# A change to a kernel

A Trainium2 kernel in raw Bass. Each change is traced through the code before it is run; then its result is given, and at the end why.

## The inputs

The reference program's inputs, by name, type and shape:

~~~text
x: float32 [2, 2048, 512]
ctx_1024: float32 [2, 77, 512]
g_xattn: float32 [1]
g_ffn: float32 [1]
L0_xattn_w_q: float32 [512, 512]
L0_xattn_w_k: float32 [512, 512]
L0_xattn_w_v: float32 [512, 512]
L0_xattn_w_o: float32 [512, 512]
L0_ffn_W_fc: float32 [2048, 512]
L0_ffn_ln_w: float32 [2048]
L0_ffn_ln_b: float32 [2048]
L0_ffn_W_proj: float32 [512, 2048]
~~~

## The kernel

This version passes the check below. Parts that the changes do not touch are left out, as marked.

~~~python
import concourse.bass as bass
from concourse import mybir
from contextlib import ExitStack
P = 128
B, T, D = 2, 2048, 512
S = 77
NH, HD = 16, 32
HF = 2048
DB = D // P
HB = HF // P
NP = T // P
HS = NH * S
# ... lines 13 to 15 left out
NCHUNK = 16
CW = 2 * HF * D // P // NCHUNK
GT = 4
NG = 2 * NP // GT
AHEAD = 3
# ... lines 21 to 37 left out
def build(nc, x, ctx_t, wq_t, wk_t, wv_t, wo_t, w_ffn, lnw, lnb, gates, out):
    f32, f16, bf16 = mybir.dt.float32, mybir.dt.float16, mybir.dt.bfloat16
# ... lines 40 to 42 left out
    ds = bass.ds
    x_v = x.rearrange("b (i p) d -> p i b d", p=P)
    out_v = out.rearrange("b (i p) d -> p i b d", p=P)
    blocks = "(k p) n -> p k n"
    keep = ExitStack()
    with keep:
        def sb(stack, name, shape, dt=f32):
            return stack.enter_context(nc.sbuf_tensor(name, shape, dt))
        def bank(stack, name, n=1):
            return stack.enter_context(nc.psum_tensor(name, [P, n * 512], f32))
        def sem(name):
            return keep.enter_context(nc.semaphore(name))
        xs = sb(keep, "xs", [P, NP, 2, D])
        wt = sb(keep, "wt", [P, NCHUNK, CW], f16)
        wfc = wt[:, 0:8, :].rearrange("p (k a) n -> p k (a n)", k=DB)
        wpr = wt[:, 8:16, :].rearrange("p k (a n) -> p (k a) n", a=2)
        ident = sb(keep, "ident", [P, P])
        ones = sb(keep, "ones", [P, P])
# ... lines 61 to 67 left out
        xn = sb(keep, "xn", [P, 2, D])
        st = sb(keep, "st", [P, 2, 6])
        mv = sb(keep, "mv", [P, 2, 2])
        ve = sb(keep, "ve", [P, 2])
        rs = sb(keep, "rs", [P, 2])
        less_mean = sb(keep, "less_mean", [P, 2])
        shift = sb(keep, "shift", [P, 2])
        NT = 2 * NP
        xs_tiles = xs[:].rearrange("p i s d -> p (i s) d")
        g_xn = sb(keep, "g_xn", [P, GT, D])
        g_st = sb(keep, "g_st", [P, GT, 6])
        g_mv = sb(keep, "g_mv", [P, GT, 2])
        g_ve = sb(keep, "g_ve", [P, GT])
        g_xt = sb(keep, "g_xt", [P, 2, DB, GT * P], f16)
        g_rs = sb(keep, "g_rs", [P, GT])
        aseq, ve_ready, rs_ready, xn_ready, shift_ready = (sem("a_" + n) for n in (
# ... lines 84 to 91 stand in the diff
            last.then_inc(aseq, 1)
            nc.vector.wait_ge(aseq, 2 * i + 1)
            nc.vector.memset(pad[:], 0.0)
            for s in range(2):
                last = nc.vector.bn_aggr(mv[:, s, :], st[:, s, :])
            last.then_inc(aseq, 1)
            if for_pool:
                return
            nc.vector.wait_ge(aseq, 2 * i + 2)
            nc.vector.tensor_scalar(ve[:], mv[:, :, 1], LN_EPS, X_SCALE ** -2, ALU.add, ALU.mult).then_inc(ve_ready, 1)
        def scale_x(i):
            nc.vector.wait_ge(rs_ready, i + 1)
            for s in range(2):
                nc.vector.tensor_scalar(xn[:, s, :], xs[:, ds(i, 1), s, :].rearrange("p a n -> p (a n)"),
                                        mv[:, s, 0:1], rs[:, s:s + 1], ALU.subtract, ALU.mult).then_inc(xn_ready, 1)
        def norm_group(g, tiles=range(GT), rest=True):
            for tt in tiles:
                last = nc.vector.bn_stats(g_st[:, tt, :], xs_tiles[:, ds(GT * g + tt, 1), :].rearrange("p a n -> p (a n)"))
# ... lines 110 to 124 stand in the diff
        wsc = sb(keep, "wsc", [P, HB])
        parts = sb(keep, "parts", [P, HB, 6], bf16)
        rest = sb(keep, "rest", [P, 2, HB])
        neg_half = sb(keep, "neg_half", [P, 8])
        ones_h = sb(keep, "ones_h", [P, 1], f16)
        att = ExitStack()
        with att:
            wq = sb(att, "wq", [P, 2, DB, D], f16)
# ... lines 133 to 141 stand in the diff
            osc = sb(att, "osc", [P, 1])
            psum = att.enter_context(nc.psum_tensor("psum", [P, 8 * 512], f32))
            sc_ps = psum[:, 0:3 * 512]
            T0, T1, T2, Q, O = (psum[:, 512 * n:512 * (n + 1)] for n in range(3, 8))
            x_in, xt_prod, xt_hi, xt_ready, q_prod, q_hi, q_ready, sc_prod = (sem("a_" + n) for n in (
                "x_in", "xt_product", "xt_hi", "xt_ready", "q_product", "q_hi", "q_ready", "scores_product"))
            ax_hi, ax_lo = sem("a_x_hi"), sem("a_x_lo")
            ax_turned = [sem("a_x_turned0"), sem("a_x_turned1")]
            wraw = wt[:].rearrange("p k n -> p (k n)").bitcast(f32).rearrange("p (w k n) -> p w k n", w=4, k=DB)
            wq_r, wk_r, wv_r, wo_r = (wraw[:, n] for n in range(4))
            def transpose_x(i, s, to):
                nc.tensor.wait_ge(xn_ready, 2 * i + s + 1)
# ... lines 154 to 156 left out
            def project_q(i, half, par, to, turned=False):
                if turned:
                    for s in range(2):
                        nc.tensor.wait_ge(ax_turned[s], 16 * i - 16)
                else:
                    nc.tensor.wait_ge(xt_ready, 2 * i + 2)
# ... lines 163 to 184 left out
            def x_high(i, s, bank_):
                nc.scalar.wait_ge(xt_prod, 2 * i + s + 1)
                nc.scalar.copy(xts[i][:, 0, :, s * P:(s + 1) * P],
                               bank_[:, :].rearrange("p (k n) -> p k n", k=DB)).then_inc(xt_hi, 1)
            def x_low(i, s, bank_):
                nc.vector.wait_ge(xt_hi, 2 * i + s + 1)
                nc.vector.tensor_tensor(xts[i][:, 1, :, s * P:(s + 1) * P], bank_[:, :].rearrange("p (k n) -> p k n", k=DB),
                                        xts[i][:, 0, :, s * P:(s + 1) * P], ALU.subtract).then_inc(xt_ready, 1)
            def q_high(i, half, par, bank_):
                nc.scalar.wait_ge(q_prod, 2 * i + half + 1)
                nc.scalar.mul(qs[par][:, 0, 2 * half:2 * half + 2, :],
                              bank_[:, :].rearrange("p (t n) -> p t n", t=2), Q_SHIFT).then_inc(q_hi, 1)
            def q_low(i, half, par, bank_):
                nc.vector.wait_ge(q_hi, 2 * i + half + 1)
                nc.vector.scalar_tensor_tensor(qs[par][:, 1, 2 * half:2 * half + 2, :].rearrange("p t n -> p (t n)"),
                                               bank_[:, :], Q_SHIFT,
                                               qs[par][:, 0, 2 * half:2 * half + 2, :].rearrange("p t n -> p (t n)"),
                                               ALU.mult, ALU.subtract).then_inc(q_ready, 1)
            def scale_x_on_act(i, s):
# ... lines 204 to 211 stand in the diff
            with tmp:
                cx = sb(tmp, "cx", [P, DB, 2 * S])
                vs = sb(tmp, "vs", [P, 2, 2, NH, VW], f16)
                spread = sb(tmp, "spread", [P, 3, NJ * P], f16)
# ... lines 216 to 227 left out
                s_wq, s_wo, s_wk, s_wv, s_cx, s_small, s_x0 = (sem(n) for n in (
                    "wq_loaded", "wo_loaded", "wk_loaded", "wv_loaded", "ctx_loaded", "small_loaded", "x0_loaded"))
                (ident_made, spread_zero, spread_made, kd_zero, vs_zero, vs_ones, max_q, max_o, max_k, max_v,
                 k_prod, v_prod, rows_prod, rows_read_a, rows_read_v, qseq, oseq, kseq, vseq, pseq, sc_q, sc_k, sc_v,
                 mx_zero, wq_hi, wq_split, k_scaled, kd_hi, kd_lo, vs_hi, vs_lo, th_done, mx_row, top_found, top_spread) = (
                    sem("s_" + n) for n in (
# ... lines 234 to 246 left out
                with nc.Block() as block:
                    @block.sync
                    def _(sp):
                        sp.dma_start(cx[:], ctx_t.rearrange(blocks, p=P)).then_inc(s_cx, 16)
                        sp.dma_start(wk_r, wk_t.rearrange(blocks, p=P)).then_inc(s_wk, 16)
                        sp.dma_start(wq_r, wq_t.rearrange(blocks, p=P)).then_inc(s_wq, 16)
                        sp.dma_start(xs[:, 0], x_v[:, 0]).then_inc(s_x0, 16)
                        sp.dma_start(wv_r, wv_t.rearrange(blocks, p=P)).then_inc(s_wv, 16)
                        sp.dma_start(wo_r, wo_t.rearrange(blocks, p=P)).then_inc(s_wo, 16)
                        sp.dma_start(lnw_s[:], lnw).then_inc(s_small, 16)
                        sp.dma_start(lnb_s[:], lnb).then_inc(s_small, 16)
# ... lines 258 to 263 stand in the diff
                        g.memset(ident[:], 0.0)
                        g.memset(ones[:], 1.0)
                        g.memset(neg_half[:], -0.5)
# ... lines 267 to 274 left out
                        def rstd(i):
                            pool.wait_ge(ve_ready, i + 1)
                            g.tensor_tensor(rs[:], ve[:], neg_half[:, 0:2], ALU.pow).then_inc(rs_ready, 1)
# ... lines 278 to 293 left out
                    def _(pe):
                        mm = nc.tensor.matmul
# ... lines 296 to 349 left out
                    def _(act):
# ... lines 351 to 370 left out
                        a.activation(vs[0:S, 0, :, :, 0:HD], v_ps.rearrange("p b (h c) -> p b h c", c=HD), ACT.Copy,
                                     scale=sc[0:S, 4:5]).then_inc(vs_hi, 1)
# ... lines 373 to 381 left out
                    def _(dve):
# ... lines 383 to 450 left out
                        for n, (part, b, half) in enumerate(ROWS):
                            if n == 5:
                                dve.wait_ge(x_in, 16)
# ... lines 454 to 465 left out
            run = ExitStack()
            with run:
                pr = sb(run, "pr", [P, 2, NJ * P])
                mxs = sb(run, "mxs", [P, 2, NH])
                pt = sb(run, "pt", [P, 2, 2, NJ * P], f16)
                rc = sb(run, "rc", [P, 2, NH])
                o = sb(run, "o", [P, 2, D])
                ot = sb(run, "ot", [P, 2, 2, DB, P], f16)
# ... lines 474 to 491 stand in the diff
                 expd, pt_prod, pt_hi, pt_ready, pv_prod, rcp, normed, ot_prod, ot_hi, ot_ready, o_prod, x_done, x_added,
                 wo_hi, wo_lo, abs_done, asum_done, g_prod, tseq, thr_made, w_cmp, w_done, pr_zero) = (sem("a_" + n) for n in (
                    "maxima", "scores_shifted", "exp_done", "pt_product", "pt_hi", "pt_ready",
                    "pv_product", "rcp_done", "o_normed", "ot_product", "ot_hi", "ot_ready", "o_product", "x_done", "x_added",
                    "wo_hi", "wo_lo", "abs_done", "abs_sums_added", "gamma_product", "threshold_seq", "thresholds_made", "w_compared", "w_done", "pr_zeroed"))
                w_in, wf_in = ([sem(f"a_{n}{k}") for k in range(2)] for n in ("w_in", "wf_in"))
                with nc.Block() as block:
                    @block.sync
                    def _(sp):
                        def load_x(i):
                            sp.dma_start(xs[:, i:i + 1], x_v[:, i:i + 1]).then_inc(x_in, 16)
                        def load_sum(c):
                            if c == 1:
                                sp.wait_ge(wo_lo, 1)
                            if c >= 2:
                                sp.wait_ge(abs_done, c - 1)
                            sp.dma_start(wf[:, 2 + c % 2], w_ffn[2 * c:2 * c + 2].rearrange("c p n -> p c n")).then_inc(wf_in[c % 2], 16)
                        def load_chunk(c):
                            if c >= 2:
                                sp.wait_ge(w_done, c - 1)
# ... lines 512 to 530 stand in the diff
                                sp.wait_ge(x_in, 16 * i + 48)
                                load_x(i + 5)
                            if i:
                                for c in range(sum(CHUNKS[0:i - 1]), sum(CHUNKS[0:i])):
# ... lines 535 to 539 left out
                    def _(pool):
                        g = nc.gpsimd
                        def rstd(i):
                            pool.wait_ge(aseq, 2 * i + 2)
                            pool.wait_ge(ax_hi, 2 * i - 4)
                            g.tensor_scalar(less_mean[:], mv[:, :, 0], -1.0, None, ALU.mult)
                            g.tensor_scalar(ve[:], mv[:, :, 1], LN_EPS, X_SCALE ** -2, ALU.add, ALU.mult).then_inc(ve_ready, 1)
                            pool.wait_ge(ve_ready, i + 1)
                            g.tensor_tensor(rs[:], ve[:], neg_half[:, 0:2], ALU.pow).then_inc(rs_ready, 1)
                            pool.wait_ge(rs_ready, i + 1)
                            g.tensor_tensor(shift[:], less_mean[:], rs[:], ALU.mult).then_inc(shift_ready, 1)
                        def x_low(i):
                            for s in range(2):
                                pool.wait_ge(ax_hi, 2 * i - 4 + s + 1)
                                g.tensor_tensor(axh[:, s, 1, :], xn[:, s, :], axh[:, s, 0, :], ALU.subtract).then_inc(ax_lo, 1)
                        def add_branch(n):
                            pool.wait_ge(x_done, n + 1)
# ... lines 557 to 567 stand in the diff
                            g.tensor_scalar(wb[:], wc[c % 2][:], thr[:, 1, w:w + 1], None, ALU.is_lt).then_inc(w_cmp, 1)
                            pool.wait_ge(w_cmp, c + 1)
                            g.tensor_tensor(wt[:, c, :], wt[:, c, :], wb[:], ALU.subtract).then_inc(w_done, 1)
                        def weight_pieces():
# ... lines 572 to 577 left out
                            g.tensor_tensor(rest[:, 1, :], lnb_s[:], parts[:, :, 3], ALU.subtract).then_inc(fseq, 1)
                            pool.wait_ge(fseq, 3)
                            g.tensor_copy(parts[:, :, 1], rest[:, 0, :])
                            g.tensor_copy(parts[:, :, 4], rest[:, 1, :]).then_inc(fseq, 1)
                            pool.wait_ge(fseq, 4)
                            g.tensor_tensor(parts[:, :, 2], rest[:, 0, :], parts[:, :, 1], ALU.subtract)
                            g.tensor_tensor(parts[:, :, 5], rest[:, 1, :], parts[:, :, 4], ALU.subtract).then_inc(pieces, 1)
                        pool.wait_ge(wo_hi, 1)
# ... lines 586 to 601 stand in the diff
                            if i >= 2:
                                add_branch(2 * i - 3)
                            for c in chunks[1:]:
# ... lines 605 to 610 left out
                    def _(pe):
                        mm = nc.tensor.matmul
# ... lines 613 to 645 left out
                        def project_o(n, s, to=O, products=range(3)):
                            pe.wait_ge(ot_ready, n + 1)
                            for m in products:
                                a, b = QKV_ORDER[m]
                                for k in range(DB):
                                    last = mm(to[:, :], ot[:, s, a, k, :], wo[:, b, k, :],
# ... lines 652 to 664 stand in the diff
                        def half(i, s, par, n=None, gamma=None):
                            n = 2 * i + s
                            known = n if isinstance(n, int) else 4
                            if known:
                                pe.wait_ge(shifted, n)
                                scores(i, s, par, sc_ps)
                            if gamma is not None:
                                pe.wait_ge(q_ready, n + 2)
                                gamma_sums(gamma)
                            if known == 3:
                                pe.wait_ge(wo_lo, 1)
                            if known >= 3:
                                project_o(n - 3, 1 - s)
                            if known >= 1:
                                transpose_p(n - 1, 1 - s)
                            pe.wait_ge(q_ready, n + 2)
                            if gamma is not None:
                                pe.wait_ge(thr_made, gamma + 1)
                            project_q(i + 1, s, 1 - par, Q, turned=(known >= 2))
                            if known >= 2:
                                transpose_o(n - 2, s)
                            if known >= 1:
                                weigh_v(n - 1, 1 - s)
                        def last_half(s):
                            n = NL - 1 + s
                            pe.wait_ge(shifted, n)
# ... lines 691 to 703 stand in the diff
                                    half(2 * m + PW + 1 + k, s, (PW + 1 + k) % 2)
                        for i in range(PW + 1 + 2 * TURNS, NP - 1):
                            half(i, 0, i % 2)
                            half(i, 1, i % 2)
                        last_half(0)
                        last_half(1)
# ... lines 710 to 717 stand in the diff
                        project_o(NL - 1, 0, products=(1, 2))
                        project_o(NL, 1, to=O_LAST)
                    @block.scalar
                    def _(act):
                        a = nc.scalar
                        def exp(n, s):
                            act.wait_ge(shifted, n + 1)
                            a.activation(pr[:, s, 0:HS], pr[:, s, 0:HS], ACT.Exp, scale=esc[:]).then_inc(expd, 1)
# ... lines 726 to 732 left out
                        def o_out(n, s, known):
                            act.wait_ge(o_prod, n + 1)
# ... lines 735 to 743 stand in the diff
                        def half(i, s, par, norm_ahead=True, sums=False):
                            n = 2 * i + s
                            known = n if isinstance(n, int) else 8
                            if known >= 3:
                                o_out(n - 3, 1 - s, known - 3)
                            if known >= 1:
                                p_high(n - 1, 1 - s)
                            exp(n, s)
                            q_high(i + 1, s, 1 - par, Q)
                            if known >= 2:
                                o_high(n - 2, s)
                            if norm_ahead:
                                scale_x_on_act(i + AHEAD, s)
                            if sums:
                                abs_sum(n)
                        def last_half(s):
                            n = NL - 1 + s
# ... lines 761 to 767 stand in the diff
                            a.copy(axh[:, s, 0, :], xn[:, s, :]).then_inc(ax_hi, 1)
                        for i in range(PW + 1):
                            half(i, 0, i % 2, sums=(i < PW))
                            half(i, 1, i % 2, sums=(i < PW))
                        with act.Fori(0, TURNS) as m:
                            for k in range(2):
# ... lines 774 to 789 stand in the diff
                        def shift_scores(tile, s, banks=sc_ps):
                            n = 2 * tile
                            grids = (banks[:, 0:1024].rearrange("p (k n) -> p k n", k=2)[:, :, 0:SIDE * S].rearrange(
# ... lines 793 to 803 left out
                            v.tensor_tensor(shifted_to[1], grids[1], tops[1].unsqueeze(2).broadcast_to([P, HPB, S]),
                                            ALU.subtract).then_inc(shifted, 1)
                        def p_low(n, s):
                            for c, (j0, j1) in enumerate(PT_BLOCKS):
                                dve.wait_ge(pt_hi, 3 * n + c + 1)
                                v.scalar_tensor_tensor(pt[:, s, 1, P * j0:P * j1], P_BANKS[c][:, 0:P * (j1 - j0)], P_SCALE,
                                                       pt[:, s, 0, P * j0:P * j1], ALU.mult, ALU.subtract).then_inc(pt_ready, 1)
# ... lines 811 to 818 left out
                        def o_low(n, s, at=O):
                            dve.wait_ge(ot_hi, n + 1)
                            v.scalar_tensor_tensor(ot[:, s, 1].rearrange("p k n -> p (k n)"), at[:, :], W_SCALE,
                                                   ot[:, s, 0].rearrange("p k n -> p (k n)"),
                                                   ALU.mult, ALU.subtract).then_inc(ot_ready, 1)
                        def add_branch(n, s, at):
# ... lines 825 to 834 stand in the diff
                        def thresholds(w):
                            dve.wait_ge(g_prod, w + 1)
                            v.tensor_scalar(thr[:, 0, w:w + 1], Q[:, 0:1], 1.0 / (HF * D), GAMMA_EPS, ALU.mult, ALU.add).then_inc(tseq, 1)
                            dve.wait_ge(tseq, 2 * w + 1)
                            v.tensor_scalar(thr[:, 1, w:w + 1], thr[:, 0, w:w + 1], -0.5, None, ALU.mult).then_inc(tseq, 1)
                            dve.wait_ge(tseq, 2 * w + 2)
# ... lines 841 to 849 stand in the diff
                                dve.wait_ge(aseq, 2 * j + 1)
                                v.memset(pad[:], 0.0)
                                for k in range(2):
                                    last = v.bn_aggr(mv[:, k, :], st[:, k, :])
                                last.then_inc(aseq, 1)
                        def half(i, s, par, stats, gamma=None):
                            n = 2 * i + s
                            known = n if isinstance(n, int) else 4
                            if gamma is not None:
                                add_sums(gamma)
# ... lines 860 to 866 stand in the diff
                            if known >= 2:
# ... lines 868 to 906 stand in the diff
                        o_low(NL, 1, at=OT_LAST)
                        norm_group(1, (2, 3))
                        add_branch(NL - 1, 0, O)
                        add_branch(NL, 1, O_LAST)
        ffn = ExitStack()
        with ffn:
            GR = 8
            NZ = 2
            DQ = HB // GT
            LEAD = 6
# ... lines 917 to 929 left out
            grs = sb(ffn, "grs", [P, GT])
            gr = sb(ffn, "gr", [P, GT])
            t1 = sb(ffn, "t1", [P, GT, D])
            s12_half = t1[:, 2:4, :].bitcast(f16).rearrange("p a (k n) -> p a k n", k=2)
# ... lines 934 to 948 stand in the diff
            stored = [sem("f_stored0"), sem("f_stored1")]
            last_stored = sem("f_last_stored")
# ... lines 951 to 954 left out
            with nc.Block() as block:
                @block.sync
                def _(sp):
                    def turn(g, tt):
                        n = GT * (g - 1) + tt + 1
                        if tt == 0 and g > 1:
                            sp.wait_ge(z_prod, HB * (g - 1))
                        sp.wait_ge(xh_ready, n)
                        sp.dma_start_transpose(g_xts[g % 2][:, 0, :, tt * P:(tt + 1) * P], xh[:, 0, tt % 2, :]).then_inc(x_turned[tt % 2], 16)
                        sp.wait_ge(xl_ready, n)
                        sp.dma_start_transpose(g_xts[g % 2][:, 1, :, tt * P:(tt + 1) * P], xh[:, 1, tt % 2, :]).then_inc(x_turned[tt % 2], 16)
                    def store(g, tt):
                        sp.wait_ge(ob_ready, GT * g + tt + 1)
# ... lines 968 to 975 left out
                    for tt in range(GT):
                        sp.wait_ge(ob_ready, GT * (NG - 1) + tt + 1)
                        sp.dma_start(out_v[:, NP - 2 + tt // 2:NP - 1 + tt // 2, tt % 2, :], t1[:, tt:tt + 1, :]).then_inc(last_stored, 16)
                    for k in range(2):
                        sp.wait_ge(stored[k], 16 * (NT - GT) // 2)
                    sp.wait_ge(last_stored, 16 * GT)
                @block.gpsimd
                def _(pool):
# ... lines 984 to 986 left out
                    g_.affine_select(out=pick[:, 0, :], in_=pick[:, 0, :], compare_op=ALU.is_ge, fill=0.0, base=2,
                                     pattern=[[0, P]], channel_multiplier=-1)
# ... lines 989 to 995 stand in the diff
                            pool.wait_ge(c_done, 1)
                            pool.wait_ge(g_xn_ready, GT * g + GT)
                        tile = xs_tiles[:, ds(GT * g + tt, 1), :].rearrange("p a n -> p (a n)")
                        g_.tensor_tensor(tile, tile, cb[:], ALU.add).then_inc(x_biased, 1)
                    def group(g, norm_ahead=True):
# ... lines 1001 to 1005 left out
                        pool.wait_ge(ge_ready, g + 1)
                        g_.tensor_tensor(grs[:], ge[:], neg_half[:, 0:GT], ALU.pow).then_inc(grs_ready, 1)
# ... lines 1008 to 1012 left out
                def _(pe):
                    mm = nc.tensor.matmul
# ... lines 1015 to 1033 left out
                    def token_sums(g, first):
# ... lines 1035 to 1044 left out
                        last.then_inc(st_prod, 1)
                    def column_sums():
                        pe.wait_ge(pieces, 1)
                        for h in range(HB):
                            last = mm(XB[0:6, :], parts[:, h, :], wpr[:, h, :], start=(h == 0), stop=(h == HB - 1))
                        last.then_inc(c6, 1)
                    def spread_sums():
                        pe.wait_ge(c6_out, 1)
                        pe.wait_ge(picked, 2)
                        mm(SB[:, :], pick[:, 0, :], colsum, start=True, stop=True)
# ... lines 1055 to 1068 stand in the diff
                            if h < HB:
                                up(g, par, h, first)
                            if first and n == 0:
# ... lines 1072 to 1078 left out
                def _(act):
                    a_ = nc.scalar
                    def x_high(g, tt, first):
                        act.wait_ge(g_xn_ready, GT * g + tt + 1)
                        if not (first and tt < 2):
                            act.wait_ge(x_turned[tt % 2], 16 * GT * (g - 1) + 32 * (tt // 2))
                        a_.copy(xh[:, 0, tt % 2, :], g_xn[:, tt, :]).then_inc(xh_ready, 1)
                    def gelu(g, h, first):
                        act.wait_ge(z_prod, HB * g + h + 1)
                        if not (first and h < GR):
                            act.wait_ge(s1_done, HB * g + h - GR + 1)
# ... lines 1090 to 1117 left out
                def _(dve):
                    v = nc.vector
                    def x_low(g, tt):
                        dve.wait_ge(xh_ready, GT * (g - 1) + tt + 1)
                        v.tensor_tensor(xh[:, 1, tt % 2, :], g_xn[:, tt, :], xh[:, 0, tt % 2, :], ALU.subtract).then_inc(xl_ready, 1)
# ... lines 1123 to 1254 left out
~~~

## The check

Each version is built for the chip and then run in the instruction-level simulator with its race detector on. The run must end, and the outputs must be finite and agree with the reference within bounds. A version can fail by a data race, a semaphore race, a deadlock, NaN or inf, wrong values, a read of memory that it has not written, or a refusal by the build. The simulator fills memory that was never written with NaN and refuses most reads of bytes that still belong to an earlier tile.

## Change 1, to the kernel above

~~~diff
--- before.py
+++ after.py
@@ -84,8 +84,9 @@
             "ln_seq", "ve_ready", "rs_ready", "xn_ready", "shift_ready"))
         s_x1 = sem("x1_loaded")
         pieces, fseq = sem("f_pieces_made"), sem("f_dve_seq")
-        gseq, g_ve_ready, g_rs_ready, g_xn_ready, g_xt_prod, g_xt_hi, g_xt_ready = (sem("f_" + n) for n in (
-            "ln_seq", "ve_ready", "rs_ready", "xn_ready", "xt_product", "xt_hi", "xt_ready"))
+        gseq, g_ve_ready, g_rs_ready, g_xn_ready, z_prod = (sem("f_" + n) for n in (
+            "ln_seq", "ve_ready", "rs_ready", "xn_ready", "z_product"))
+        Z_BANKS = (6, 0)
         def norm_x(i, for_pool=False):
             for s in range(2):
                 last = nc.vector.bn_stats(st[:, s, :], xs[:, ds(i, 1), s, :].rearrange("p a n -> p (a n)"))
@@ -110,15 +111,15 @@
             if not rest:
                 return
             last.then_inc(gseq, 1)
-            nc.vector.wait_ge(gseq, 2 * g + 1)
+            nc.vector.wait_ge(gseq, 2 * g - 1)
             nc.vector.memset(pad[:], 0.0)
             for tt in range(GT):
                 last = nc.vector.bn_aggr(g_mv[:, tt, :], g_st[:, tt, :])
             last.then_inc(gseq, 1)
-            nc.vector.wait_ge(gseq, 2 * g + 2)
+            nc.vector.wait_ge(gseq, 2 * g)
             nc.vector.tensor_scalar(g_ve[:], g_mv[:, :, 1], LN_EPS, X_SCALE ** -2, ALU.add, ALU.mult).then_inc(g_ve_ready, 1)
         def scale_group(g, tiles=range(GT)):
-            nc.vector.wait_ge(g_rs_ready, g + 1)
+            nc.vector.wait_ge(g_rs_ready, g)
             for tt in tiles:
                 nc.vector.tensor_scalar(g_xn[:, tt, :], xs_tiles[:, ds(GT * g + tt, 1), :].rearrange("p a n -> p (a n)"),
                                         g_mv[:, tt, 0:1], g_rs[:, tt:tt + 1], ALU.subtract, ALU.mult).then_inc(g_xn_ready, 1)
@@ -133,9 +134,10 @@
             wo = sb(att, "wo", [P, 2, DB, D], f16)
             kd = sb(att, "kd", [P, 2, 2, HS], f16)
             vd = sb(att, "vd", [P, 2, 2, NJ, 3 * VW], f16)
-            lent = g_xt[:].rearrange("p a k n -> p (a k n)").rearrange("p (b a k n) -> p b a k n", b=2, a=2, k=DB)
-            xts = (lent[:, 0], sb(att, "xt", [P, 2, DB, 2 * P], f16)[:])
-            qs = (lent[:, 1], sb(att, "q", [P, 2, DB, 2 * P], f16)[:])
+            lent_x = g_xt[:, 0].rearrange("p k n -> p (k n)").rearrange("p (a k n) -> p a k n", a=2, k=DB)
+            lent_q = g_xn[:, 0:2].rearrange("p t n -> p (t n)").bitcast(f16).rearrange("p (a k n) -> p a k n", a=2, k=DB)
+            xts = (lent_x, sb(att, "xt", [P, 2, DB, 2 * P], f16)[:])
+            qs = (lent_q, sb(att, "q", [P, 2, DB, 2 * P], f16)[:])
             axh = sb(att, "axh", [P, 2, 2, D], f16)
             esc = sb(att, "esc", [P, 1])
             sc = sb(att, "sc", [P, 8])
@@ -204,8 +206,11 @@
                 nc.scalar.wait_ge(shift_ready, i - AHEAD + 1)
                 nc.scalar.wait_ge(ax_lo, 2 * i - 5 + s)
                 nc.scalar.wait_ge(ax_turned[s], 16 * i - 32)
-                tile = xs[:, ds(i, 1), s, :].rearrange("p a n -> p (a n)")
-                nc.scalar.activation(xn[:, s, :], tile, ACT.Identity, bias=shift[:, s:s + 1], scale=rs[:, s:s + 1])
+                again = isinstance(i, int) and i >= NP
+                tile = xs[:, ds(i - NP if again else i, 1), s, :].rearrange("p a n -> p (a n)")
+                full = nc.scalar.activation(xn[:, s, :], tile, ACT.Identity, bias=shift[:, s:s + 1], scale=rs[:, s:s + 1])
+                if again:
+                    full.then_inc(g_xn_ready, 1)
                 nc.scalar.activation(axh[:, s, 0, :], tile, ACT.Identity, bias=shift[:, s:s + 1],
                                      scale=rs[:, s:s + 1]).then_inc(ax_hi, 1)
             tmp = ExitStack()
@@ -258,6 +263,9 @@
                         sp.dma_start(gate[:], gates).then_inc(s_small, 16)
                         sp.dma_start(xs[:, 1], x_v[:, 1]).then_inc(s_x1, 16)
                         sp.dma_start(xs[:, 2], x_v[:, 2]).then_inc(x_in, 16)
+                        for i in (3, 4):
+                            sp.wait_ge(x_in, 16 * i - 32)
+                            sp.dma_start(xs[:, i], x_v[:, i]).then_inc(x_in, 16)
                     @block.gpsimd
                     def _(pool):
                         g = nc.gpsimd
@@ -474,18 +482,18 @@
                 wc = [sb(run, f"wc{k}", [P, CW]) for k in range(2)]
                 wf = wt[:].rearrange("p k n -> p (k n)").bitcast(f32).rearrange("p (k a n) -> p k a n", k=4, a=2)
                 asum = sb(run, "asum", [P, 8])
+                gelu_pad = sb(run, "gelu_pad", [P, 1])
                 asum2 = sb(run, "asum2", [P, 2])
                 PW = 4
                 wb = sb(run, "wb", [P, CW], f16)
                 branch = sb(run, "branch", [P, 2, D])
-                CHUNKS = (0, 0, 1, 1, 1, 2, 1, 1, 1, 2, 1, 1, 1, 2, 1, 0)
+                CHUNKS = (0, 0, 0, 1, 2, 1, 1, 2, 1, 1, 2, 1, 1, 2, 1, 0)
                 PT_BLOCKS = ((0, 4), (4, 8), (8, NJ))
                 P_BANKS = (T0, T1, T2)
                 V_BANKS = (T0, T1)
                 V_BOTH = psum[:, 3 * 512:5 * 512].rearrange("p (a c) -> p a c", a=2)[:, :, 0:8 * VW].rearrange(
                     "p a (h c) -> p a h c", h=8)
-                GROUP = (Q, Q, sc_ps[:, 0:512], sc_ps[:, 512:1024])
-                OT_LAST, O_LAST = Q, sc_ps[:, 1024:1536]
+                OT_LAST, O_LAST = sc_ps[:, 512:1024], sc_ps[:, 1024:1536]
                 NL = 2 * NP - 1
                 TURNS = 3
                 (maxd, shifted,
@@ -512,19 +520,20 @@
                             sp.dma_start(wc[c % 2][:], w_ffn[c:c + 1].rearrange("c p n -> p (c n)")).then_inc(w_in[c % 2], 16)
                         def turn_x(i, s):
                             sp.wait_ge(ax_lo, 2 * (i - 2) + s + 1)
-                            sp.wait_ge(q_prod, 2 * i - 2)
-                            sp.dma_start_transpose(xts[i % 2][:, :, :, s * P:(s + 1) * P].rearrange("p a k n -> p (a k) n"),
+                            if i < NP:
+                                sp.wait_ge(q_prod, 2 * i - 2)
+                                to = xts[i % 2][:, :, :, s * P:(s + 1) * P]
+                            else:
+                                sp.wait_ge(q_prod, 2 * NP)
+                                to = g_xt[:, :, :, (2 * (i - NP) + s) * P:(2 * (i - NP) + s + 1) * P]
+                            sp.dma_start_transpose(to.rearrange("p a k n -> p (a k) n"),
                                                    axh[:, s].rearrange("p a n -> p (a n)")).then_inc(ax_turned[s], 16)
-                        load_x(3)
                         load_sum(0)
                         load_chunk(0)
                         load_chunk(1)
-                        sp.wait_ge(x_in, 32)
-                        load_x(4)
                         for i in range(NP):
-                            if i + 2 < NP:
-                                turn_x(i + 2, 0)
-                                turn_x(i + 2, 1)
+                            turn_x(i + 2, 0)
+                            turn_x(i + 2, 1)
                             if i < PW:
                                 load_sum(2 * i + 1)
                             if i + 5 < NP:
@@ -557,11 +566,13 @@
                             tile = xs[:, n // 2, n % 2, :]
                             g.tensor_tensor(tile, tile, branch[:, n % 2, :], ALU.add).then_inc(x_added, 1)
                         def group_rstd(n):
-                            pool.wait_ge(g_ve_ready, n + 1)
+                            pool.wait_ge(g_ve_ready, n)
                             g.tensor_tensor(g_rs[:], g_ve[:], neg_half[:, 0:GT], ALU.pow).then_inc(g_rs_ready, 1)
                         def ternarize(c):
                             w = c // 8
                             pool.wait_ge(w_in[c % 2], 16 * (c // 2) + 16)
+                            if c % 8 == 0:
+                                pool.wait_ge(thr_made, w + 1)
                             g.tensor_scalar(wt[:, c, :], wc[c % 2][:], thr[:, 0, w:w + 1], None, ALU.is_gt)
                             if c:
                                 pool.wait_ge(w_done, c)
@@ -586,16 +597,11 @@
                         g.tensor_tensor(wo[:, 1].rearrange("p k n -> p (k n)"), wo_r.rearrange("p k n -> p (k n)"),
                                         wo[:, 0].rearrange("p k n -> p (k n)"), ALU.subtract).then_inc(wo_lo, 1)
                         for i in range(NP):
-                            if i + 2 < NP:
-                                x_low(i + 2)
+                            x_low(i + 2)
                             if i >= 2:
                                 add_branch(2 * i - 4)
-                            if i + AHEAD < NP:
+                            if i + AHEAD < NP + 2:
                                 rstd(i + AHEAD)
-                            if i in (PW // 2, PW):
-                                pool.wait_ge(thr_made, 2 * i // PW)
-                            if i == NP - 2:
-                                group_rstd(0)
                             chunks = range(sum(CHUNKS[0:i]), sum(CHUNKS[0:i + 1]))
                             for c in chunks[0:1]:
                                 ternarize(c)
@@ -652,13 +658,16 @@
                                               start=(m == 0 and k == 0), stop=(m == 2 and k == DB - 1))
                             if 2 in products:
                                 last.then_inc(o_prod, 1)
-                        def transpose_group(tt):
-                            pe.wait_ge(g_xn_ready, tt + 1)
-                            if tt == 1:
-                                pe.wait_ge(g_xt_ready, 1)
+                        def first_up(h):
+                            for s in range(2):
+                                pe.wait_ge(ax_turned[s], 16 * NP)
+                            pe.wait_ge(w_done, NCHUNK // 2)
+                            to = psum[:, 512 * Z_BANKS[h]:512 * (Z_BANKS[h] + 1)]
                             for k in range(DB):
-                                last = nc.tensor.transpose(GROUP[tt][:, k * P:(k + 1) * P], g_xn[:, tt, k * P:(k + 1) * P], ident[:])
-                            last.then_inc(g_xt_prod, 1)
+                                for a in range(2):
+                                    last = mm(to, wfc[:, k, h * P:(h + 1) * P], g_xt[:, a, k, :],
+                                              start=(k == 0 and a == 0), stop=(k == DB - 1 and a == 1))
+                            last.then_inc(z_prod, 1)
                         def gamma_sums(w):
                             pe.wait_ge(asum_done, w + 1)
                             mm(Q[:, 0:1], ones[:], asum2[:, w:w + 1], start=True, stop=True).then_inc(g_prod, 1)
@@ -691,13 +700,15 @@
                             scores(NP - 1, s, 1, sc_ps)
                             project_o(n - 3, 1 - s)
                             transpose_p(n - 1, 1 - s)
-                            transpose_group(s)
                             transpose_o(n - 2, s)
+                            if s:
+                                pe.wait_ge(q_ready, 2 * NP)
+                                first_up(0)
                             weigh_v(n - 1, 1 - s)
                         pe.wait_ge(pr_zero, 1)
                         for i in range(PW + 1):
-                            half(i, 0, i % 2, gamma={PW // 2: 0, PW: 1}.get(i))
-                            half(i, 1, i % 2)
+                            half(i, 0, i % 2)
+                            half(i, 1, i % 2, gamma={PW // 2: 0, PW: 1}.get(i))
                         with pe.Fori(0, TURNS) as m:
                             for k in range(2):
                                 for s in range(2):
@@ -710,8 +721,7 @@
                         project_o(NL - 2, 1)
                         transpose_p(NL, 1)
                         transpose_o(NL - 1, 0)
-                        transpose_group(2)
-                        transpose_group(3)
+                        first_up(1)
                         weigh_v(NL, 1)
                         project_o(NL - 1, 0, products=(0,))
                         transpose_o(NL, 1, to=OT_LAST)
@@ -735,9 +745,6 @@
                             if known >= 2:
                                 act.wait_ge(x_added, n - 1)
                             a.activation(branch[:, s, :], O[:, :], ACT.Copy, scale=osc[:]).then_inc(x_done, 1)
-                        def group_high(tt):
-                            act.wait_ge(g_xt_prod, tt + 1)
-                            a.copy(g_xt[:, 0, :, tt * P:(tt + 1) * P], GROUP[tt].rearrange("p (k n) -> p k n", k=DB)).then_inc(g_xt_hi, 1)
                         def abs_sum(c):
                             act.wait_ge(wf_in[c % 2], 16 * (c // 2) + 16)
                             a.activation(wf[:, 2 + c % 2], wf[:, 2 + c % 2], ACT.Abs, accum_out=asum[:, c:c + 1]).then_inc(abs_done, 1)
@@ -761,7 +768,6 @@
                             o_out(n - 3, 1 - s, n - 3)
                             p_high(n - 1, 1 - s)
                             exp(n, s)
-                            group_high(s)
                             o_high(n - 2, s)
                         a.copy(wo[:, 0], wo_r).then_inc(wo_hi, 1)
                         for s in range(2):
@@ -774,16 +780,15 @@
                                 for s in range(2):
                                     half(2 * m + PW + 1 + k, s, (PW + 1 + k) % 2)
                         for i in range(PW + 1 + 2 * TURNS, NP - 1):
-                            half(i, 0, i % 2, norm_ahead=(i + AHEAD < NP))
-                            half(i, 1, i % 2, norm_ahead=(i + AHEAD < NP))
+                            half(i, 0, i % 2, norm_ahead=(i + AHEAD < NP + 2))
+                            half(i, 1, i % 2, norm_ahead=(i + AHEAD < NP + 2))
                         last_half(0)
                         last_half(1)
                         o_out(NL - 2, 1, NL)
                         p_high(NL, 1)
                         o_high(NL - 1, 0)
-                        group_high(2)
-                        group_high(3)
                         o_high(NL, 1, at=OT_LAST)
+                        a.activation(gelu_pad[:], osc[:], ACT.Gelu)
                     @block.vector
                     def _(dve):
                         v = nc.vector
@@ -825,10 +830,6 @@
                             dve.wait_ge(o_prod, n + 1)
                             tile = xs[:, n // 2, s, :]
                             v.scalar_tensor_tensor(tile, at[:, :], osc[:], tile, ALU.mult, ALU.add).then_inc(x_done, 1)
-                        def group_low(tt):
-                            dve.wait_ge(g_xt_hi, tt + 1)
-                            v.tensor_tensor(g_xt[:, 1, :, tt * P:(tt + 1) * P], GROUP[tt].rearrange("p (k n) -> p k n", k=DB),
-                                            g_xt[:, 0, :, tt * P:(tt + 1) * P], ALU.subtract).then_inc(g_xt_ready, 1)
                         def add_sums(w):
                             dve.wait_ge(abs_done, PW * (w + 1))
                             v.tensor_reduce(asum2[:, w:w + 1], asum[:, PW * w:PW * (w + 1)], AX.X, ALU.add).then_inc(asum_done, 1)
@@ -841,9 +842,12 @@
                             v.tensor_scalar(thr[:, 0, w:w + 1], thr[:, 1, w:w + 1], -1.0, None, ALU.mult).then_inc(thr_made, 1)
                         def stats_ahead(i, s):
                             j = i + AHEAD
-                            if s == 0:
+                            again = isinstance(i, int) and j >= NP
+                            if again:
+                                dve.wait_ge(x_added, 2 * (j - NP) + s + 1)
+                            elif s == 0:
                                 dve.wait_ge(x_in, 16 * i + 32)
-                            last = v.bn_stats(st[:, s, :], xs[:, ds(j, 1), s, :].rearrange("p a n -> p (a n)"))
+                            last = v.bn_stats(st[:, s, :], xs[:, ds(j - NP if again else j, 1), s, :].rearrange("p a n -> p (a n)"))
                             if s:
                                 last.then_inc(aseq, 1)
                                 dve.wait_ge(shift_ready, i)
@@ -860,7 +864,12 @@
                             shift_scores(n, s)
                             if gamma is not None:
                                 thresholds(gamma)
-                            stats(i + 1, s)
+                            if not known:
+                                dve.wait_ge(x_in, 32)
+                                norm_x(AHEAD, for_pool=True)
+                                dve.wait_ge(aseq, 2 * AHEAD + 2)
+                            if stats:
+                                stats(i + 1, s)
                             if known >= 1:
                                 p_low(n - 1, 1 - s)
                             q_low(i + 1, s, 1 - par, Q)
@@ -868,39 +877,27 @@
                                 o_low(n - 2, s)
                             if known >= 1:
                                 norm_o(n - 1, 1 - s)
-                        def group_stats(i, s):
-                            if s == 0:
-                                dve.wait_ge(x_added, GT)
-                            norm_group(0, (2 * s, 2 * s + 1), rest=(s == 1))
-                        def group_scale(i, s):
-                            scale_group(0, (2 * s, 2 * s + 1))
-                        STATS = {NP - 4: lambda i, s: None, NP - 3: group_stats, NP - 2: group_scale}
                         def last_half(s):
                             n = NL - 1 + s
                             shift_scores(n, s)
                             p_low(n - 1, 1 - s)
-                            group_low(s)
                             o_low(n - 2, s)
                             norm_o(n - 1, 1 - s)
                         v.memset(pr[:, :, HS:NJ * P], 0.0).then_inc(pr_zero, 1)
-                        dve.wait_ge(x_in, 32)
-                        norm_x(AHEAD, for_pool=True)
                         for i in range(PW + 1):
-                            half(i, 0, i % 2, stats_ahead, gamma={PW // 2: 0, PW: 1}.get(i))
-                            half(i, 1, i % 2, stats_ahead)
+                            half(i, 0, i % 2, stats_ahead)
+                            half(i, 1, i % 2, stats_ahead, gamma={PW // 2: 0, PW: 1}.get(i))
                         with dve.Fori(0, TURNS) as m:
                             for k in range(2):
                                 for s in range(2):
                                     half(2 * m + PW + 1 + k, s, (PW + 1 + k) % 2, stats_ahead)
                         for i in range(PW + 1 + 2 * TURNS, NP - 1):
-                            half(i, 0, i % 2, STATS.get(i, stats_ahead))
-                            half(i, 1, i % 2, STATS.get(i, stats_ahead))
+                            half(i, 0, i % 2, stats_ahead if i < NP - 2 else None)
+                            half(i, 1, i % 2, stats_ahead if i < NP - 2 else None)
                         last_half(0)
                         last_half(1)
                         p_low(NL, 1)
                         o_low(NL - 1, 0)
-                        group_low(2)
-                        group_low(3)
                         norm_o(NL, 1)
                         dve.wait_ge(x_added, 2 * GT)
                         norm_group(1, (0, 1), rest=False)
@@ -934,15 +931,13 @@
             colsum = t1[0:6, 0, :]
             pick = t1[0:6, 1, 0:2 * P].rearrange("p (a n) -> p a n", a=2)
             ob = sb(ffn, "ob", [P, 2, D])
-            Z = [bank(ffn, f"Z{k}") for k in range(NZ)]
-            R = [bank(ffn, f"R{k}") for k in range(GT)]
-            XB = bank(ffn, "XB")
-            SB = bank(ffn, "SB")
+            banks = bank(ffn, "banks", 8)
+            Z, R, (XB, SB) = ([banks[:, 512 * n:512 * (n + 1)] for n in ns] for ns in (Z_BANKS, (1, 2, 3, 4), (5, 7)))
             (picked, c6, c6_out, cwb, c_done,
-             z_prod, gelu_done, sq_done, s1_done, s2_done, gw_hi, gw_ready, r_prod, st_prod, sseq, ge_ready, grs_ready,
+             gelu_done, sq_done, s1_done, s2_done, gw_hi, gw_ready, r_prod, st_prod, sseq, ge_ready, grs_ready,
              r_read, fin, ob_ready, sums_hi, sums_lo, sums_out, x_biased, xh_ready, xl_ready) = (sem("f_" + n) for n in (
                 "pick_made", "column_sums", "column_sums_out", "column_sums_bcast", "consts_done",
-                "z_product", "gelu_done",
+                "gelu_done",
                 "sq_done", "s1_done", "s2_done", "gw_hi", "gw_ready", "r_product", "stats_product", "stats_seq", "ge_ready",
                 "grs_ready", "r_read", "final_seq", "ob_ready", "sums_hi", "sums_lo", "sums_out", "x_biased", "x_hi", "x_lo"))
             x_turned = [sem("f_x_turned0"), sem("f_x_turned1")]
@@ -989,7 +984,7 @@
                     g_.affine_select(out=pick[:, 1, :], in_=pick[:, 1, :], compare_op=ALU.is_ge, fill=0.0, base=-3,
                                      pattern=[[0, P]], channel_multiplier=1).then_inc(picked, 1)
                     def rstd(g):
-                        pool.wait_ge(g_ve_ready, g + 1)
+                        pool.wait_ge(g_ve_ready, g)
                         g_.tensor_tensor(g_rs[:], g_ve[:], neg_half[:, 0:GT], ALU.pow).then_inc(g_rs_ready, 1)
                     def bias(g, tt):
                         if tt == 0:
@@ -1055,14 +1050,12 @@
                         mm(XB[:, :], pick[:, 1, :], colsum, start=True, stop=True).then_inc(cwb, 1)
                     def group(g, par, first=False):
                         if first:
-                            pe.wait_ge(g_xt_ready, GT)
+                            column_sums()
                         else:
                             pe.wait_ge(x_turned[0], 16 * GT * g)
                             pe.wait_ge(x_turned[1], 16 * GT * g)
-                        for h in range(LEAD):
+                        for h in range(NZ if first else 0, LEAD):
                             up(g, par, h, first)
-                            if first and h == 2:
-                                column_sums()
                         for n in range(HB):
                             down(g, n // GT, n % GT, first)
                             h = n + LEAD
~~~

### Trace

1. Inventory, in diff order.
 - Semaphores: `g_xt_*` go; `z_prod` moves up; `Z_BANKS = (6, 0)`.
 - `norm_group`/`scale_group` thresholds drop by one group.
 - `xts[0]` lies in `g_xt[:, 0]`, `qs[0]` in `g_xn[:, 0:2]` as f16.
 - `scale_x_on_act` gains tiles 16 and 17, which read `xs` 0 and 1 again.
 - `xs` 3 and 4 load in the setup block.
 - `gelu_pad`, `CHUNKS`, and `OT_LAST` (bank 6 to bank 1) change.
 - `turn_x` gets targets in `g_xt`; the Pool's `x_low`/`rstd` run to tile 17; `thr_made` is waited for in `ternarize`.
 - PE: `first_up(0)`, `first_up(1)`; gamma moves to s=1.
 - ACT and DVE lose the group work; `stats_ahead` handles tiles 16 and 17.
 - FFN: one eight-bank tensor, group 0 starts at h=2, `column_sums` is first.

2. Shapes. `g_xt[:, 0]` is 4*512 = 2048 f16, and `a=2,k=4,n=256` needs 2048. `g_xn[:, 0:2]` is 1024 f32 = 2048 f16. The bitcast follows the same flatten-then-bitcast form as `wraw`. The transpose target `g_xt[:, :, :, c:c+128]` has strides 2048 and 512, so `(a k)` merges with step 512; column starts are multiples of 256 bytes. `gelu_pad` adds one small column. `osc` already serves as a full per-partition scale.

3. Group counts. Group 0 no longer increments `gseq`, `g_ve_ready` or `g_rs_ready`. Group 1 increments `gseq` to 1 and waits 2*1-1 = 1, then increments to 2 and waits 2. `group_rstd(1)` waits `g_ve_ready` 1, and `scale_group(1)` waits `g_rs_ready` 1. `g_xn_ready` still gets four increments for group 0, from ACT, so group 1's wait `GT*g+tt+1` = 5 keeps its meaning.

4. Are the early x loads ordered? Tile 2 raises `x_in` to 16; tile 3 is issued after 16, tile 4 after 32. The semaphore never has two loads in flight here. The run block's sp waits `16*0+48` before tile 5. DVE waits 32 for tile 3 and 16*1+32 = 48 for tile 4. Whether setup borrows `xs` 3 or 4 as scratch is in left-out lines.

5. The DVE start moves `norm_x(3)` behind `shift_scores(0)`. It brings `aseq` from 6 to 8, and the added wait for 8 keeps `stats_ahead(1, 0)` from overwriting `st` before `bn_aggr` has read it. `stats_ahead(1, 1)` waits `shift_ready` 1, from Pool `rstd(3)`, which needs `aseq` 8 and `ax_hi` 2 (two initial ACT copies). No cycle.

6. Stats to the end: j runs 4..17 for i = 0..13, so `aseq` ends at 8+28 = 36; `rstd(17)` waits 36. The loop covers i = 5..10, j up to 14, so j >= NP occurs only with Python ints (12, 13). Tile 16 waits `x_added` 1 and 2, tile 17 waits 3 and 4. ACT's later read of `xs` 0 and 1 is ordered after those adds through `aseq`, then `shift_ready`.

7. The ACT chain: `ax_hi` gets 2 + 15*2 = 32, and Pool `x_low(17)` waits 31 and 32. `turn_x` runs 2..17, giving 16 transposes per s = 256; `first_up` waits 16*16 = 256.

8. Does `turn_x(16)` deadlock? It waits `q_prod` 32, made by PE `half(14,1)`. ACT `half(14,0)` ends with `scale_x_on_act(17,0)`, waiting `ax_turned[0]` 240, which includes the tile-16 transpose. So PE `half(14,1)` must reach `project_q(15,1)` using only what ACT did before that wait. It needs:
 - `shifted` 29 (DVE);
 - `ot_ready` 27, from `o_high(26)`, earlier in the same ACT half;
 - exp 28, also earlier;
 - `q_ready` 31, from `q_high(15,0)`, earlier too;
 - `ax_turned` 224, tiles 2..15.
 All come first, so the chain moves. The printed calls ask no more; `transpose_p`'s own waits are left out.

9. The other condition is `ax_lo` 29: Pool iteration 14 starts with `x_low(16)`, after iteration 13's work. `rstd(16)` needs `aseq` 34 from DVE `half(12)`, and ternarize 13 and 14 need loads that sp issues in its iterations 12 and 13 by the printed range (its body is left out). Nothing there needs `turn_x(16)`. Chunk 15 is consumed after `x_low(16)`, hence no circle through sp.

10. `CHUNKS` sums to 16. Prefix sums: 0,0,0,0,1,3,4,5,7,8,9,11,12,13,15,16. Chunk 0 falls in iteration 3 and waits `thr_made` 1 from `half(2,1)`. Chunk 8 falls in iteration 9 and waits `thr_made` 2, after all eight abs sums, which occupied wt chunks 8..15. The removed Pool waits are covered.

11. Gamma at s=1: n = 5, PE waits `q_ready` 7, the last Q value read; `gamma_sums` writes Q, DVE reads it in `thresholds`, and `project_q` waits `thr_made`. DVE runs `thresholds` before its next `q_low`. `abs_done` 4 comes from ACT `half(1,1)`. The bank alternates safely.

12. Overlays. Tile 16 lands on `g_xt[:, 0]`, which held tile 14's x; `q_prod` 32 puts all projections behind it. `qs[0]` holds tile 14 until its scores; `g_xn` is next written for group 1 after the attention work. Other uses of `g_xn` or `g_xt` in setup are not printed.

13. Banks. `first_up(0)` writes bank 6 after `q_ready` 32, so ACT and DVE have read Q; `OT_LAST` has left bank 6. `first_up(1)` writes bank 0 after `transpose_p(NL,1)`, which needs the exp of scores 31 and thereby `shifted` 32; the wait inside is left out, but `exp` itself waits `shifted`. Bank 1 receives `OT_LAST`, bank 2 `O_LAST`; both are clear of banks 0 and 6. Each group starts with `start=True` and closes before its bank is reused; the Trainium skill's PSUM page says first_mm clears bits over the whole bank, harmless with one open group per bank.

14. Weights for `first_up`: `w_done` 8 covers `wfc` = chunks 0..7. Pool's later chunks touch other bytes.

15. Does Z survive to the FFN? `psum` and `banks` both take all eight banks, so offsets coincide: Z is 6 and 0. FFN matmuls skip h=0,1; R uses 1..4, XB 5, SB 7. `z_prod` stands at 2, and `gelu` waits 1 and 2. No clear stands between in the printed lines; the Trainium skill's PSUM page has data persist until written. `column_sums` waits `pieces` and writes bank 5, disjoint from Z.

16. Forecast. No printed line gives a cycle, a miscount or an overlap. The riskiest access is the FFN's read of Z banks filled under the attention tensor, closed by `Z_BANKS` with the full eight-bank allocation and the `z_prod` waits. Second is the transpose onto lent `g_xt`, closed by `sp.wait_ge(q_prod, 2 * NP)`. Left-out setup lines keep some doubt. The version should pass.

Verdict before the run: it passes the check (chance of passing: 77 in 100).

### Result

The version read memory that it had not written, or went out of bounds.

~~~text
RuntimeError: Attempt to read data for psum tensor banks (id: 2) accessed memory that's potentially conflicting with
  - psum (line 145, 
~~~

## Why change 1 failed

Another version passed the same check. Against the failing version:

~~~diff
--- before.py
+++ after.py
@@ -48,8 +48,6 @@
     with keep:
         def sb(stack, name, shape, dt=f32):
             return stack.enter_context(nc.sbuf_tensor(name, shape, dt))
-        def bank(stack, name, n=1):
-            return stack.enter_context(nc.psum_tensor(name, [P, n * 512], f32))
         def sem(name):
             return keep.enter_context(nc.semaphore(name))
         xs = sb(keep, "xs", [P, NP, 2, D])
@@ -142,7 +140,7 @@
             esc = sb(att, "esc", [P, 1])
             sc = sb(att, "sc", [P, 8])
             osc = sb(att, "osc", [P, 1])
-            psum = att.enter_context(nc.psum_tensor("psum", [P, 8 * 512], f32))
+            psum = keep.enter_context(nc.psum_tensor("psum", [P, 8 * 512], f32))
             sc_ps = psum[:, 0:3 * 512]
             T0, T1, T2, Q, O = (psum[:, 512 * n:512 * (n + 1)] for n in range(3, 8))
             x_in, xt_prod, xt_hi, xt_ready, q_prod, q_hi, q_ready, sc_prod = (sem("a_" + n) for n in (
@@ -931,8 +929,7 @@
             colsum = t1[0:6, 0, :]
             pick = t1[0:6, 1, 0:2 * P].rearrange("p (a n) -> p a n", a=2)
             ob = sb(ffn, "ob", [P, 2, D])
-            banks = bank(ffn, "banks", 8)
-            Z, R, (XB, SB) = ([banks[:, 512 * n:512 * (n + 1)] for n in ns] for ns in (Z_BANKS, (1, 2, 3, 4), (5, 7)))
+            Z, R, (XB, SB) = ([psum[:, 512 * n:512 * (n + 1)] for n in ns] for ns in (Z_BANKS, (1, 2, 3, 4), (5, 7)))
             (picked, c6, c6_out, cwb, c_done,
              gelu_done, sq_done, s1_done, s2_done, gw_hi, gw_ready, r_prod, st_prod, sseq, ge_ready, grs_ready,
              r_read, fin, ob_ready, sums_hi, sums_lo, sums_out, x_biased, xh_ready, xl_ready) = (sem("f_" + n) for n in (
~~~

The message reports a read through `banks` of PSUM bytes and calls the access potentially conflicting with `psum`. In attention, `first_up(0)` and `first_up(1)` write banks 6 and 0 through `psum[:, 512 * Z_BANKS[h]:...]`. The tensor comes from `att.enter_context(...)`. The FFN then opens `banks = bank(ffn, "banks", 8)` over the same bytes: 8*512 f32 is 16 KiB per partition, all of PSUM.

`for h in range(NZ if first else 0, LEAD)` skips h = 0 and 1, so nothing writes banks 6 and 0 under `banks` before their first use. The reader is likely `gelu` at h = 0 or 1, which `z_prod` = 2 lets through. The deciding rule is in the check: it refuses a read of bytes that still belong to an earlier tile.

The repair takes `psum` from `keep` and slices `Z` from `psum`, so writer and reader share one live tensor. Removing the `bank` helper is only cleanup. No address or wait changes in the printed lines. This satisfies the ownership rule without curing a missing order.

On a chip the bytes would probably be right (not run). Both tensors fill PSUM, `z_prod` is incremented by the last matmul itself, and the Trainium skill's page on PSUM says nothing resets data within a process. Only the checker objects.

The trace in hindsight. Step 15 went wrong. It reached the exact place, "`psum` and `banks` both take all eight banks, so offsets coincide", and closed it with physical persistence and the `z_prod` count. That answers what the silicon keeps, not what the check allows. It was assumed that equal addresses make equal ownership, although the check says a read of bytes still belonging to an earlier tile is refused.

Three printed facts showed the failure: `psum` on the `att` stack, `banks` as a new tensor on `ffn`, and `range(NZ if first else 0, LEAD)`, which leaves Z without a write under its new name. Step 16 repeated the error by calling this the riskiest access and naming `Z_BANKS` as its closing line.

The before-version was protected because its first group ran `for h in range(LEAD)`, writing both Z banks before `gelu` read them.

To carry over. When a change carries data across the end of one allocation scope into a tensor newly allocated over the same bytes, check that the reader's tensor was itself written before the read; matching addresses and a satisfied semaphore do not pass this simulator's ownership check.
